# A change to a kernel

A Trainium2 kernel in raw Bass. Each change is traced through the code before it is run; then its result is given, and at the end why.

## The inputs

From the reference program:

~~~python
kernel_name = 'mk_macaron_d2_jaxref_r4_a6fd8c'
~~~

The reference program's inputs, by name, type and shape:

~~~text
L0_attn_hidden_states: float32 [2, 2048, 256]
L0_attn_in_proj_w: float32 [1024, 256]
L0_attn_conv_w: float32 [512, 1, 4]
L0_attn_conv_b: float32 [512]
L0_attn_x_proj_w: float32 [96, 512]
L0_attn_dt_proj_w: float32 [512, 64]
L0_attn_dt_proj_b: float32 [512]
L0_attn_dt_ln_w: float32 [64]
L0_attn_b_ln_w: float32 [16]
L0_attn_c_ln_w: float32 [16]
L0_attn_A_log: float32 [512, 16]
L0_attn_D: float32 [512]
L0_attn_out_proj_w: float32 [256, 512]
L0_ffn_W_exp: float32 [256, 1024]
L0_ffn_b_exp: float32 [1024]
L0_ffn_up_weights: float32 [10, 512, 2, 2]
L0_ffn_up_bias: float32 [1024]
L0_ffn_down_weights: float32 [10, 512, 2, 2]
L0_ffn_W_con: float32 [1024, 256]
L0_ffn_b_con: float32 [256]
L0_ffn_down_bias: float32 [256]
L1_attn_w_qkv: float32 [768, 256]
L1_attn_w_out: float32 [256, 256]
L1_ffn_gate_w: float32 [8, 256]
L1_ffn_fc1_w: float32 [8, 1024, 256]
L1_ffn_fc1_b: float32 [8, 1, 1024]
L1_ffn_fc2_w: float32 [8, 1024, 256]
L1_ffn_fc2_b: float32 [8, 1, 256]
~~~

## The kernel

This version passes the check below. Parts that the changes do not touch are left out, as marked.

~~~python
from contextlib import ExitStack
import concourse.bass as bass
from concourse import mybir
F32 = mybir.dt.float32
BF16 = mybir.dt.bfloat16
F32R = mybir.dt.float32r
I32 = mybir.dt.int32
ALU = mybir.AluOpType
ACT = mybir.ActivationFunctionType
AX = mybir.AxisListType
P = 128
BATCH, SEQ, D = 2, 2048, 256
TOK = BATCH * SEQ
KD = D // P
BLK = 512
NBLK = TOK // BLK
TPB = BLK // P
# ... lines 18 to 23 left out
INNER, STATE, TAPS, RANK = 512, 16, 4, 64
IB = INNER // P
XD = RANK + 2 * STATE
# ... lines 27 to 31 left out
QT = SEQ // P
# ... lines 33 to 37 left out
class Room:
    def __init__(self, nc, ctx, tag):
        self.nc, self.ctx, self.tag = nc, ctx, tag
    def sb(self, name, shape, dt=F32):
        return self.ctx.enter_context(self.nc.sbuf_tensor(f"{self.tag}_{name}", shape, dt))
    def ps(self, name, shape, dt=F32):
        return self.ctx.enter_context(self.nc.psum_tensor(f"{self.tag}_{name}", shape, dt))
    def sem(self, name):
        sem = self.nc.alloc_semaphore(f"{self.tag}_{name}")
        Room.sems.append(sem)
        return sem
# ... lines 49 to 53 left out
def tiles(dram, i, n=TPB):
    return dram[bass.ds(i * (n * P), n * P), :].rearrange("(j p) d -> p j d", p=P)
# ... lines 56 to 62 left out
def ln_vector(nc, dve, i, x, xn, stat, mv, s, n=TPB):
    ops = 3 * n + 2
    dve.wait_ge(s["x_loaded"], 16 * (i + 1))
# ... lines 66 to 72 left out
    nc.vector.tensor_scalar(mv[:, 0:n, 1], mv[:, 0:n, 1], LN_EPS, None, ALU.add).then_inc(s["ln"], 1)
    dve.wait_ge(s["rstd_ready"], i + 1)
    dve.wait_ge(s["xT_ps_ready"], KD * i)
    for j in range(n):
        nc.vector.tensor_scalar(xn[:, j, :], x[:, j, :], mv[:, j, 0:1], s["rstd"][:, j:j + 1],
                                ALU.subtract, ALU.mult).then_inc(s["ln"], 1)
# ... lines 79 to 82 left out
def ln_transpose(nc, pe, i, xn, xT_ps, ident, s, n=TPB):
    pe.wait_ge(s["ln"], (i + 1) * (3 * n + 2))
    pe.wait_ge(s["xT_ready"], KD * i)
    for k in range(KD):
        for j in range(n):
            t = nc.tensor.transpose(xT_ps[k][:, j * P:(j + 1) * P], xn[:, j, k * P:(k + 1) * P], ident[:])
        t.then_inc(s["xT_ps_ready"], 1)
def ln_high(nc, act, i, xT, xT_ps, s, used, count):
    for k in range(KD):
        act.wait_ge(s["xT_ps_ready"], KD * i + k + 1)
# ... lines 93 to 98 left out
def ln_room(r, n=TPB, split=True):
# ... lines 100 to 108 left out
    s = {k: r.sem(k) for k in ("x_loaded", "ln", "rstd_ready", "xT_ps_ready", "xT_high_ready", "xT_ready")}
    s["rstd"] = r.sb("rstd", [P, n])
    return x, xn, stat, mv, xT_ps, xT, s
def fold_block(nc, g, a):
    with ExitStack() as ctx:
# ... lines 114 to 124 left out
        base_in = r.sem("base_in")
        const_in = r.sem("const_in")
        w_in = [[r.sem(f"w_{n}_in{b}") for b in range(2)] for n in ("up", "down")]
        dv = r.sem("dv")
        rows = r.sem("rows")
        turned = r.sem("turned")
        biased = r.sem("biased")
        taken = r.sem("taken")
# ... lines 133 to 135 left out
        def _(sp):
# ... lines 137 to 139 left out
            for st in range(STAGES):
                for m, name in enumerate(("up_w", "down_w")):
# ... lines 142 to 144 left out
                    sp.dma_start(w[m][st % 2][:], a[name][st, :].partition_broadcast(P)).then_inc(w_in[m][st % 2], 16)
# ... lines 146 to 156 left out
        def _(dve):
            dve.wait_ge(base_in, 48)
            for st in range(STAGES):
                for m in range(2):
                    s = 2 ** st if m == 0 else 2 ** (STAGES - 1 - st)
                    dve.wait_ge(w_in[m][st % 2], 16 * (st // 2 + 1))
                    for k in range(KD):
# ... lines 164 to 168 left out
                        for i in range(2):
                            nc.vector.tensor_tensor(q[i], wi[:, i], si[:, i:i + 1].to_broadcast(list(q[i].shape)),
                                                    ALU.mult).then_inc(dv, 1)
                        dve.wait_ge(dv, n0 + 2)
                        nc.vector.tensor_tensor(do, q[0], q[1], ALU.add).then_inc(dv, 1)
# ... lines 174 to 176 left out
            nc.vector.tensor_tensor(con_bias[:, 0, :], con_bias[:, 0, :], con_bias[:, 1, :], ALU.add).then_inc(dv, 1)
            dve.wait_ge(dv, STAGES * PER + 2)
            nc.vector.tensor_scalar(g["half_bias"][:], con_bias[:, 0, :], 0.5, None, ALU.mult).then_inc(dv, 1)
# ... lines 180 to 182 left out
        def _(pool):
# ... lines 184 to 186 left out
            for st in range(STAGES):
                pool.wait_ge(w_in[0][st % 2], 16 * (st // 2 + 1))
# ... lines 189 to 192 left out
                for i in range(2):
                    nc.gpsimd.tensor_tensor(q[i], wi[:, i], si[:, i:i + 1].to_broadcast(list(q[i].shape)),
                                            ALU.mult).then_inc(rows, 1)
                pool.wait_ge(rows, st * 3 + 2)
                nc.gpsimd.tensor_tensor(do, q[0], q[1], ALU.add).then_inc(rows, 1)
            pool.wait_ge(rows, STAGES * 3)
            pool.wait_ge(const_in, 80)
            nc.gpsimd.tensor_tensor(row[1][:], row[0][:], up_bias[:], ALU.add).then_inc(rows, 1)
# ... lines 201 to 227 left out
def ffn_block(nc, tag, g, x_in, x_out):
    with ExitStack() as ctx:
# ... lines 230 to 238 left out
        w_high, w_low = r.sem("w_high"), r.sem("w_low")
        h_ps = [r.ps(f"h_ps{i}", [P, BLK]) for i in range(3)]
        y_ps = [r.ps(f"y_ps{i}", [P, BLK])[:, 0:D] for i in range(3)]
        xb_ready, h_ps_ready, hid_ready, low_ready, y_ps_ready, y_ready, stored = (
            r.sem(n) for n in ("xb_ready", "h_ps_ready", "hid_ready", "low_ready", "y_ps_ready", "y_ready", "stored"))
        block = ctx.enter_context(nc.Block())
        LAST = NBLK - 1
        @block.sync
        def _(sp):
            def load(i):
                sp.dma_start(x[:], tiles(x_in, i)).then_inc(s["x_loaded"], 16)
            def store(i):
                sp.wait_ge(y_ready, TPB * (i + 1))
                sp.dma_start(tiles(x_out, i), y[:]).then_inc(stored, 16)
# ... lines 253 to 259 left out
            sp.wait_ge(stored, 16 * NBLK)
        @block.gpsimd
        def _(pool):
            def biased(i):
                pool.wait_ge(s["x_loaded"], 16 * (i + 1))
                pool.wait_ge(y_ready, TPB * i)
                nc.gpsimd.tensor_tensor(xb[:], x[:], g["half_bias"][:].unsqueeze(1).to_broadcast([P, TPB, D]),
                                        ALU.add).then_inc(xb_ready, 1)
# ... lines 268 to 271 left out
        def _(dve):
            def take_y(i):
                dve.wait_ge(xb_ready, i + 1)
                dve.wait_ge(stored, 16 * i)
                for j in range(TPB):
                    dve.wait_ge(y_ps_ready, TPB * i + j + 1)
                    nc.vector.scalar_tensor_tensor(out=y[:, j, :], in0=y_ps[j % 3], scalar=0.5,
                                                   in1=xb[:, j, :], op0=ALU.mult, op1=ALU.add)\
                        .then_inc(y_ready, 1)
# ... lines 281 to 297 left out
        def _(act):
            def take_xT(i):
                ln_high(nc, act, i, xT, xT_ps, s, h_ps_ready, FM * i)
            def gelu(i):
                act.wait_ge(low_ready, FM * i)
                act.wait_ge(y_ps_ready, TPB * i)
                for m in range(FM):
                    act.wait_ge(h_ps_ready, FM * i + m + 1)
                    for h in (hid_high, hid):
                        nc.scalar.activation(h[:, m, :], h_ps[m % 3][:], ACT.Gelu, bias=g["b_up"][:, m:m + 1],
                                             scale=1.0).then_inc(hid_ready, 1)
# ... lines 309 to 311 left out
            with act.Fori(0, LAST) as i:
# ... lines 313 to 316 left out
        def _(pe):
# ... lines 318 to 325 left out
            def down(i):
                for j in range(TPB):
                    pe.wait_ge(y_ready, TPB * i + max(j - 2, 0))
# ... lines 329 to 336 left out
            with pe.Fori(0, LAST) as i:
# ... lines 338 to 342 left out
def inproj_block(nc, g, a, x_in, proj_T):
    with ExitStack() as ctx:
# ... lines 345 to 352 left out
        w_in, w_high, w_low, p_ps_ready, o_ready, padded = (
            r.sem(n) for n in ("w_in", "w_high", "w_low", "p_ps_ready", "o_ready", "padded"))
        stored = [r.sem(f"stored{h}") for h in range(2)]
        block = ctx.enter_context(nc.Block())
        LAST = NBLK - 1
        BPB = NBLK // BATCH
        PARTS = [(0, BPB, 0), (BPB, LAST, 1)]
        @block.sync
        def _(sp):
            out3 = proj_T.rearrange("(k p) t -> p k t", p=P)
            def load(i):
                sp.dma_start(x[:], tiles(x_in, i)).then_inc(s["x_loaded"], 16)
            def store(i, b):
                for h in range(2):
                    sp.wait_ge(o_ready, NM * i + (h + 1) * IB)
                    sp.dma_start(out3[:, h * IB:(h + 1) * IB, bass.ds(i * BLK + (b * (TAPS - 1) + 1), BLK)], o[h][:])\
                        .then_inc(stored[h], 16)
            load(0)
            sp.dma_start(w[:], a["in_proj_T"].rearrange("(k p) n -> p k n", p=P)).then_inc(w_in, 16)
# ... lines 372 to 376 left out
            for lo, hi, b in PARTS:
                with sp.Fori(lo, hi) as i:
# ... lines 379 to 383 left out
            sp.wait_ge(stored[0], 16 * NBLK)
            sp.wait_ge(stored[1], 16 * NBLK)
        @block.gpsimd
        def _(pool):
            with pool.Fori(0, NBLK) as i:
                ln_gpsimd(nc, pool, i, mv, s)
        @block.vector
        def _(dve):
# ... lines 392 to 395 left out
            with dve.Fori(1, NBLK) as i:
# ... lines 397 to 399 left out
        def _(act):
            def take_xT(i):
                ln_high(nc, act, i, xT, xT_ps, s, p_ps_ready, NM * i)
            def take(i):
                for m in range(NM):
                    if m % IB == 0:
                        act.wait_ge(stored[m // IB], 16 * i)
# ... lines 407 to 411 left out
                    t.then_inc(o_ready, 1)
            act.wait_ge(w_in, 16)
            nc.scalar.copy(ws[0][:], w[:]).then_inc(w_high, 1)
            take_xT(0)
            with act.Fori(0, LAST) as i:
# ... lines 417 to 420 left out
        def _(pe):
            def project(i):
                pe.wait_ge(s["xT_ready"], KD * (i + 1))
                for m in range(NM):
                    pe.wait_ge(o_ready, NM * i + max(m - 3, 0))
# ... lines 426 to 431 left out
            with pe.Fori(0, LAST) as i:
                project(i)
                ln_transpose(nc, pe, i + 1, xn, xT_ps, g["ident"], s)
            project(LAST)
def mamba_block(nc, g, a, x_in, proj_T, bc_T, x_out):
    with ExitStack() as ctx:
        r = Room(nc, ctx, "mam")
        QS = 4
        NQ = STATE // QS
        NG = NQ * IB
        conv_w = r.sb("conv_w", [P, IB, TAPS])
        conv_b = r.sb("conv_b", [P, IB])
        diag = r.sb("diag", [P, IB, TAPS, P])
        w_x = r.sb("w_x", [P, IB, XD])
        w_dt = r.sb("w_dt", [RANK, INNER])
        b_dt = r.sb("b_dt", [P, IB])
        ln_w = r.sb("ln_w", [XD, 1])
        skip = r.sb("skip", [P, IB])
        keep = r.sb("keep", [P, NBLK + 1])
        w_out = r.sb("w_out", [P, IB, D])
        hs = r.sb("hs", [P, IB, BLK + TAPS - 1])
        u = [r.sb(f"u{b}", [P, IB, BLK]) for b in range(2)]
# ... lines 454 to 462 stand in the diff
        Bq = [r.sb(f"Bq{b}", [P, QS, BLK]) for b in range(2)]
        Cq = [r.sb(f"Cq{b}", [P, QS, BLK]) for b in range(2)]
        dA = [r.sb(f"dA{b}", [P, QS, BLK]) for b in range(2)]
        dBu = [r.sb(f"dBu{b}", [P, QS, BLK]) for b in range(2)]
# ... lines 467 to 481 stand in the diff
        LAST = NBLK - 1
        NORM = 9
# ... lines 484 to 489 stand in the diff
                eng.wait_ge(s[name], value)
        def all_steps(eng, step, end):
            step(0, 0, True, False)
            with eng.Fori(0, (NBLK - 2) // 2) as i:
                step(i * 2 + 1, 1, False, False)
                step(i * 2 + 2, 0, False, False)
            step(LAST, LAST % 2, False, True)
            if end:
                end()
        @block.sync
        def _(sp):
            BPB = NBLK // BATCH
            def load_hs(n, b):
                wait(sp, "conv_ps_ready", IB * n)
                sp.dma_start(hs[:], proj3[:, 0:IB, bass.ds(n * BLK + b * (TAPS - 1), BLK + TAPS - 1)])\
                    .then_inc(s["hs_in"], 16)
            def load_quad(c, quad):
                G = c * NG + (quad - 2) * IB
                b = quad % 2
                rows = bc_T[quad * QS:quad * QS + QS, bass.ds(c * BLK + BLK, BLK)]
                wait(sp, "dBu_ready", G + IB)
                sp.dma_start(Bq[b][:], rows.partition_broadcast(P)).then_inc(B_in[b], 16)
                rows = bc_T[STATE + quad * QS:STATE + quad * QS + QS, bass.ds(c * BLK + BLK, BLK)]
                wait(sp, "hC_ready", G + IB)
                sp.dma_start(Cq[b][:], rows.partition_broadcast(P)).then_inc(C_in[b], 16)
            def store_bc(n):
                sp.wait_ge(s["xdT_ready"], n + 1)
# ... lines 517 to 539 stand in the diff
            for dst, name in ((conv_b, "conv_b"), (b_dt, "dt_bias"), (skip, "D")):
                sp.dma_start(dst[:], a[name]).then_inc(s["w_in"], 16)
            sp.dma_start(w_dt[:], a["dt_proj_T"]).then_inc(s["w_in"], 16)
            sp.dma_start(ln_w[:], a["xd_ln_w"]).then_inc(s["w_in"], 16)
            sp.dma_start(keep[:], a["keep"]).then_inc(s["w_in"], 16)
            load_hs(0, 0)
            store_bc(0)
# ... lines 547 to 559 stand in the diff
        def _(pool):
            def norms(n):
# ... lines 562 to 596 stand in the diff
            def take_xdT(n):
                act.wait_ge(s["xT_ps_ready"], n + 1)
# ... lines 599 to 645 stand in the diff
                dve.wait_ge(s["norm"], NORM * n + 5)
                nc.vector.tensor_scalar(ms[:, 0, :], ms[:, 0, :], 1.0 / RANK, RMS_EPS, ALU.mult, ALU.add)\
                    .then_inc(s["norm"], 1)
                nc.vector.tensor_scalar(ms[:, 1:3, :], ms[:, 1:3, :], 1.0 / STATE, RMS_EPS, ALU.mult, ALU.add)\
                    .then_inc(s["norm"], 1)
            def scale(n):
                dve.wait_ge(s["rms_ready"], n + 1)
                nc.vector.tensor_tensor(xd[:, :, 0:RANK], xd[:, :, 0:RANK],
                                        rms[:, 0, :].unsqueeze(2).to_broadcast([P, TPB, RANK]), ALU.mult)\
                    .then_inc(s["norm"], 1)
# ... lines 656 to 677 stand in the diff
                    dve.wait_ge(s["dBu_ready"], G + 1)
                    wait(dve, "y_summed", G - 1)
                    wait(dve, "kept", G)
                    for m in range(QS):
                        dve.wait_ge(s["dA_ready"], QS * G + m + 1)
                        nc.vector.tensor_tensor_scan(hb[:, m, :], dA[gi % 2][:, m, :], dBu[gi % 2][:, m, :],
                                                     h_last[:, gi, m:m + 1], ALU.mult, ALU.add)\
                            .then_inc(s["scanned"], 1)
                    dve.wait_ge(s["scanned"], QS * (G + 1))
                    nc.vector.tensor_tensor(h_last[:, gi, :], hb[:, :, BLK - 1], keep[:, bass.ds(c + 1, 1)]
                                            .to_broadcast([P, QS]), ALU.mult).then_inc(s["kept"], 1)
                    dve.wait_ge(s["kept"], G + 1)
# ... lines 690 to 707 stand in the diff
                for tap in range(TAPS):
                    nc.vector.tensor_scalar(diag[:, k, tap, :], g["ident"][:], conv_w[:, k, tap:tap + 1], None,
                                            ALU.mult).then_inc(s["diags"], 1)
# ... lines 711 to 735 stand in the diff
                                             start=(k == 0), stop=(k == IB - 1))
                t.then_inc(s["xd_ps_ready"], 1)
            def turn(n):
                pe.wait_ge(s["norm"], NORM * (n + 1))
                wait(pe, "xdT_ready", n)
# ... lines 741 to 763 stand in the diff
                for gi in range(NG):
                    k, quad, G = gi % IB, gi // IB, c * NG + gi
                    pe.wait_ge(s["hC_ready"], G + 1)
                    if quad == 0:
                        wait(pe, "y_ready", FIN * (IB * (c - 1) + k) + 1)
                    for m in range(QS):
# ... lines 770 to 791 stand in the diff
        stat = r.sb("stat", [P, NT, 6])
        mv = r.sb("mv", [P, NT + 1, 2])
        rstd = r.sb("rstd", [P, NT])
        xT = [r.sb(f"xT{b}", [P, KD, BLK]) for b in range(2)]
        w = r.sb("w", [P, KD, NE])
        x = r.sb("x", [P, NT, D])
        logits = r.sb("logits", [P, NT, NE])
        e = r.sb("e", [P, NT, NE])
        t = r.sb("t", [P, NT, NE])
        hot = r.sb("hot", [P, TOPK, NT, NE])
        best = r.sb("best", [P, TOPK, NT])
        m = r.sb("m", [P, NT])
        rank = r.sb("rank", [P, NE])
        first_slot = r.sb("first_slot", [P, NE])
        outside = r.sb("outside", [P, TOPK, NT])
        earlier = r.sb("earlier", [P, P])
        ones = r.sb("ones", [P, P])
        total = r.sb("total", [P, TOPK, NT, NE])
        upto = r.sb("upto", [P, TOPK, NT, NE])
        place = r.sb("place", [P, NT, NE])
        loc = r.sb("loc", [P, NT])
        slot = r.sb("slot", [P, NT])
        fits = r.sb("fits", [P, TOPK, NT])
# ... lines 815 to 819 left out
        x_loaded = [r.sem(f"x{i}_loaded") for i in range(NBLK)]
        (w_in, stats, rstds, normed, xT_full, xT_taken, l_full, l_taken, cleared, rt, exped, chosen, counted, placed,
         scattered) = (r.sem(n) for n in ("w_in stats rstds normed xT_full xT_taken l_full l_taken cleared rt "
# ... lines 823 to 826 left out
        def wait(eng, sem, value):
            if not (isinstance(value, int) and value <= 0):
                eng.wait_ge(sem, value)
        @block.sync
        def _(sp):
            for i in range(2):
                sp.dma_start(x[:, i * TPB:(i + 1) * TPB, :], tiles(x_in, i)).then_inc(x_loaded[i], 16)
            for dst, name in ((rank[:], "rank"), (first_slot[:], "first_slot"),
                              (outside[:].rearrange("p j t -> p (j t)"), "outside"),
                              (earlier[:], "earlier"), (ones[:], "ones")):
                sp.dma_start(dst, a[name]).then_inc(w_in, 16)
            sp.dma_start(w[:], a["gate_T"].rearrange("(k p) e -> p k e", p=P)).then_inc(w_in, 16)
            for i in range(2, NBLK):
                sp.dma_start(x[:, i * TPB:(i + 1) * TPB, :], tiles(x_in, i)).then_inc(x_loaded[i], 16)
# ... lines 841 to 844 left out
        def _(pool):
            for i in range(NBLK):
# ... lines 847 to 850 left out
            for j in range(TOPK):
                pool.wait_ge(placed, j + 1)
                for i in range(NT):
                    nc.gpsimd.indirect_dma_start(
                        out=slots_dram, out_offset=bass.IndirectOffsetOnAxis(ap=put[:, j, i:i + 1], axis=0),
# ... lines 856 to 859 left out
        def _(dve):
            def statistics(i):
                mine = range(i * TPB, (i + 1) * TPB)
                dve.wait_ge(x_loaded[i], 16)
# ... lines 864 to 871 left out
                nc.vector.tensor_scalar(var, var, LN_EPS, None, ALU.add).then_inc(stats, 1)
            def normalise(i):
                dve.wait_ge(rstds, i + 1)
                for j in range(i * TPB, (i + 1) * TPB):
                    ins = nc.vector.tensor_scalar(x[:, j, :], x[:, j, :], mv[:, j, 0:1], rstd[:, j:j + 1],
                                                  ALU.subtract, ALU.mult)
# ... lines 878 to 882 left out
            for i in range(NBLK):
                if i + 1 < NBLK:
# ... lines 885 to 888 left out
            take_logits(NBLK - 2)
            take_logits(NBLK - 1)
# ... lines 891 to 897 left out
            def choose(j):
                done(nc.vector.tensor_reduce(best[:, j, :], e[:], AX.X, ALU.max))
                done(nc.vector.tensor_tensor(t[:], e[:], over(best[:, j, :], NT), ALU.is_equal))
                done(nc.vector.tensor_tensor(t[:], t[:], rank[:].unsqueeze(1).to_broadcast([P, NT, NE]), ALU.mult))
# ... lines 902 to 904 left out
            def place_all(j):
                dve.wait_ge(counted, 2 * (j + 1))
                done(nc.vector.tensor_copy(total[:, j], total_ps[j]))
                for ex in range(NE):
                    start = upto[:, 0, NT - 1, ex:ex + 1] if j else 0.0
                    ins = nc.vector.tensor_tensor_scan(upto[:, j, :, ex], ones[:, 0:NT], total[:, j, :, ex], start,
                                                       ALU.mult, ALU.add)
# ... lines 912 to 914 left out
                done(nc.vector.tensor_tensor(place[:], place[:], before_ps[j], ALU.add))
                done(nc.vector.tensor_tensor(place[:], place[:], hot[:, j], ALU.mult))
                done(nc.vector.tensor_reduce(loc[:], place[:], AX.X, ALU.add))
                done(nc.vector.tensor_tensor(place[:], hot[:, j], first_slot[:].unsqueeze(1)
                                             .to_broadcast([P, NT, NE]), ALU.mult))
                done(nc.vector.tensor_reduce(slot[:], place[:], AX.X, ALU.add))
                done(nc.vector.tensor_tensor(slot[:], slot[:], loc[:], ALU.add))
                done(nc.vector.tensor_scalar(fits[:, j], loc[:], float(CAP), None, ALU.is_lt))
                done(nc.vector.tensor_tensor(slot[:], slot[:], fits[:, j], ALU.mult))
                done(nc.vector.tensor_copy(g["take"][:, j * NT:(j + 1) * NT], slot[:]))
                done(nc.vector.tensor_scalar(loc[:], fits[:, j], -1.0, 1.0, ALU.mult, ALU.add))
                done(nc.vector.tensor_tensor(loc[:], loc[:], outside[:, j], ALU.mult))
                done(nc.vector.tensor_tensor(loc[:], loc[:], slot[:], ALU.add))
                nc.vector.tensor_copy(put[:, j], loc[:]).then_inc(placed, 1)
            dve.wait_ge(l_taken, NBLK)
            dve.wait_ge(w_in, W_IN)
# ... lines 931 to 933 left out
            done(nc.vector.tensor_reduce(m[:], e[:], AX.X, ALU.add))
            done(nc.vector.reciprocal(m[:], m[:]))
            done(nc.vector.tensor_tensor(e[:], e[:], over(m[:], NT), ALU.mult))
# ... lines 937 to 959 left out
        def _(pe):
            def turn(i):
# ... lines 962 to 968 left out
            def gate(i):
# ... lines 970 to 976 left out
            pe.wait_ge(w_in, W_IN)
# ... lines 978 to 986 left out
def expert_block(nc, tag, g, a, slots_dram, done_dram):
    with ExitStack() as ctx:
# ... lines 989 to 1006 left out
        s = {n: r.sem(n) for n in names}
# ... lines 1008 to 1013 left out
        def _(sp):
            w1_v = a["fc1_T"].rearrange("(k p) n -> p k n", p=P)
            w2_v = a["fc2"].rearrange("(m p) d -> p m d", p=P)
            def load_w1(e):
                on(sp, "w1_split", e)
                sp.dma_start(w1[:], w1_v[:, :, bass.ds(e * EH, EH)]).then_inc(s["w1_in"], 16)
            def load_w2(e):
                on(sp, "w2_split", e)
                sp.dma_start(w2[:], w2_v[:, bass.ds(e * EM, EM), :]).then_inc(s["w2_in"], 16)
            def load_b1(e):
                on(sp, "hid_ready", 2 * EM * HPE * e)
                sp.dma_start(b1[:], a["b1"][bass.ds(e * P, P), :]).then_inc(s["b1_in"], 16)
            def load_b2(e):
                on(sp, "y_ready", TPB * HPE * e)
                sp.dma_start(b2[:], a["b2"][bass.ds(e * D, D)].partition_broadcast(P)).then_inc(s["b2_in"], 16)
            def load_x(i):
                on(sp, "xT_ps_ready", KD * i)
                sp.dma_start(x[:], tiles(slots_dram, i)).then_inc(s["x_in"], 16)
            def store(i):
                sp.wait_ge(s["y_ready"], TPB * (i + 1))
                sp.dma_start(tiles(done_dram, i), y[:]).then_inc(s["stored"], 16)
# ... lines 1035 to 1051 left out
            sp.wait_ge(s["stored"], 16 * STEPS)
# ... lines 1053 to 1072 left out
        def _(pe):
            def turn(i):
                pe.wait_ge(s["x_in"], 16 * (i + 1))
                on(pe, "xT_ready", KD * i)
                for k in range(KD):
# ... lines 1078 to 1080 left out
                    t.then_inc(s["xT_ps_ready"], 1)
# ... lines 1082 to 1115 left out
        def _(act):
            def high_xT(i):
                for k in range(KD):
                    act.wait_ge(s["xT_ps_ready"], KD * i + k + 1)
# ... lines 1120 to 1141 left out
        def _(dve):
# ... lines 1143 to 1150 left out
            def take_y(i, e):
                dve.wait_ge(s["b2_in"], 16 * (e + 1))
                on(dve, "stored", 16 * i)
                for j in range(TPB):
                    dve.wait_ge(s["y_ps_ready"], TPB * i + j + 1)
                    nc.vector.tensor_tensor(y[:, j, :], y_ps[j % 3], b2[:], ALU.add).then_inc(s["y_ready"], 1)
# ... lines 1157 to 1168 left out
def combine_block(nc, tag, g, x_in, done_dram, x_out):
    with ExitStack() as ctx:
# ... lines 1171 to 1174 left out
        x_loaded = [r.sem(f"x_loaded{b}") for b in range(2)]
        stored = [r.sem(f"stored{b}") for b in range(2)]
        fetched = [r.sem(f"fetched{b}") for b in range(NB)]
        added = r.sem("added")
        block = ctx.enter_context(nc.Block())
        @block.sync
        def _(sp):
            def load(i):
                if i >= 2:
                    sp.wait_ge(stored[i % 2], 16 * (i // 2))
                sp.dma_start(x[i % 2][:], tiles(x_in, i)).then_inc(x_loaded[i % 2], 16)
            load(0)
            load(1)
            for i in range(NBLK):
                sp.wait_ge(added, 2 * TPB * (i + 1))
                sp.dma_start(tiles(x_out, i), x[i % 2][:]).then_inc(stored[i % 2], 16)
                if i + 2 < NBLK:
                    load(i + 2)
            for b in range(2):
                sp.wait_ge(stored[b], 16 * (NBLK // 2))
# ... lines 1195 to 1206 left out
        def _(dve):
            for i in range(NT):
                b, t = i // TPB % 2, i % TPB
                dve.wait_ge(x_loaded[b], 16 * (i // TPB // 2 + 1))
                dve.wait_ge(fetched[i % NB], 32 * (i // NB + 1))
                for j in range(TOPK):
# ... lines 1213 to 1215 left out
                    nc.vector.scalar_tensor_tensor(out=x[b][:, t, :], in0=got[j][i % NB][:],
                                                   scalar=g["share"][:, c:c + 1], in1=x[b][:, t, :],
                                                   op0=ALU.mult, op1=ALU.add).then_inc(added, 1)
# ... lines 1219 to 1221 left out
def qkv_block(nc, g, a, qkv, x_in):
    with ExitStack() as ctx:
# ... lines 1224 to 1230 left out
        w_in, w_high, w_low, qk_full, qk_taken, v_full, v_taken, padded = (
            r.sem(n) for n in ("w_in", "w_high", "w_low", "qk_full", "qk_taken", "v_full", "v_taken", "padded"))
        block = ctx.enter_context(nc.Block())
        LAST = NBLK - 1
        BPB = NBLK // BATCH
# ... lines 1236 to 1238 left out
        def _(sp):
            sp.dma_start(x[:], tiles(x_in, 0)).then_inc(s["x_loaded"], 16)
            for name, t in w.items():
                sp.dma_start(t[:], a[name].rearrange("(k p) n -> p k n", p=P)).then_inc(w_in, 16)
            with sp.Fori(0, LAST) as i:
                sp.wait_ge(s["ln"], LN_OPS * (i + 1))
                sp.dma_start(x[:], tiles(x_in, i + 1)).then_inc(s["x_loaded"], 16)
# ... lines 1246 to 1272 left out
        def _(act):
# ... lines 1274 to 1281 left out
            act.wait_ge(w_in, 16 * 3)
# ... lines 1283 to 1317 left out
def attend_block(nc, g, a, qkv, x_in, x_out):
    with ExitStack() as ctx:
# ... lines 1320 to 1328 left out
        xr = r.sb("xr", [P, D])
# ... lines 1330 to 1357 left out
        s = {n: r.sem(n) for n in names}
        block = ctx.enter_context(nc.Block())
        LAST = NT - 1
        N_IN = 7
        def wait(eng, name, value):
            if not (isinstance(value, int) and value <= 0):
                eng.wait_ge(s[name], value)
# ... lines 1365 to 1376 left out
        def _(sp):
# ... lines 1378 to 1383 left out
            for dst, src in ((hmask[:], a["hmask"]), (identb[:], a["identb"]), (ones[0:1, :], a["ones_row"]),
# ... lines 1385 to 1387 left out
                sp.dma_start(dst, src).then_inc(s["w_in"], 16)
            def tile(t, p, b):
                wait(sp, "o_ready", t)
                sp.dma_start(xr[:], x_in[bass.ds(t * P, P), :]).then_inc(s["xr_in"], 16)
                if not is_first(t):
                    sp.dma_start(x_out[bass.ds((t - 1) * P, P), :], o[:]).then_inc(s["stored"], 16)
            all_tiles(sp, tile)
            sp.wait_ge(s["o_ready"], NT)
            sp.dma_start(x_out[LAST * P:NT * P, :], o[:]).then_inc(s["stored"], 16)
# ... lines 1397 to 1470 left out
                nc.vector.tensor_tensor(o[:], T_ps[1][:, 0:D], xr[:], ALU.add).then_inc(s["o_ready"], 1)
# ... lines 1472 to 1550 left out
        def _(pe):
# ... lines 1552 to 1562 left out
            def scores(t, p, b, gr):
                first = isinstance(t, int) and t % QT == 0
# ... lines 1565 to 1625 left out
            def project_out(t, last):
                pe.wait_ge(s["OT_taken"], t + 1)
                if not last:
                    pe.wait_ge(s["PT1_taken"], (t + 1) * NGR + 3)
                for k in range(KD):
                    m = nc.tensor.matmul(T_ps[1][:, 0:D], OT[:, k, :], wo_T[:, k, :],
                                         start=(k == 0), stop=(k == KD - 1))
                m.then_inc(s["out_ready"], 1)
# ... lines 1634 to 1638 left out
            def tile(t, p, b):
                last = is_last(t)
# ... lines 1641 to 1730 left out
    before = np.where((col >= row) | (col % SPARSE == 0), 0, NEG)
# ... lines 1732 to 1739 left out
        earlier=(row < col).astype(f32), ones=np.ones((P, P), f32),
# ... lines 1741 to 1759 left out
~~~

## The check

Each version is built for the chip and then run in the instruction-level simulator with its race detector on. The run must end, and the outputs must be finite and agree with the reference within bounds. A version can fail by a data race, a semaphore race, a deadlock, NaN or inf, wrong values, a read of memory that it has not written, or a refusal by the build. The simulator fills memory that was never written with NaN and refuses most reads of bytes that still belong to an earlier tile.

## Change 1, to the kernel above

~~~diff
--- before.py
+++ after.py
@@ -454,9 +454,9 @@
         dt = [r.sb(f"dt{b}", [P, IB, BLK]) for b in range(2)]
         dtu = [r.sb(f"dtu{b}", [P, IB, BLK]) for b in range(2)]
         soft = r.sb("soft", [P, IB, BLK])
-        gate = r.sb("gate", [P, IB, BLK])
+        gate = [r.sb(f"gate{b}", [P, IB, BLK]) for b in range(2)]
         xd = r.sb("xd", [P, TPB, XD])
-        xsq = r.sb("xsq", [P, TPB, XD])
+        xsq = soft[:].rearrange("p k t -> p (k t)")[:, 0:TPB * XD].rearrange("p (j f) -> p j f", j=TPB)
         ms = r.sb("ms", [P, 3, TPB])
         rms = r.sb("rms", [P, 3, TPB])
         xdT = r.sb("xdT", [XD, BLK])
@@ -467,15 +467,15 @@
         h = [r.sb(f"h{b}", [P, QS, BLK]) for b in range(2)]
         h_last = r.sb("h_last", [P, NG, QS])
         xr = r.sb("xr", [P, TPB, D])
-        o = r.sb("o", [P, TPB, D])
         y_ps = [r.ps(f"y_ps{k}", [P, BLK]) for k in range(IB)]
         rot_ps = [r.ps(f"rot_ps{k}", [P, BLK]) for k in range(2)]
         xd_ps = r.ps("xd_ps", [P, TPB, P])
         xT_ps = r.ps("xT_ps", [P, BLK])
-        names = ("w_in hs_in gate_in x_loaded conv_ps_ready u_ready xd_ps_ready norm rms_ready xT_ps_ready "
+        names = ("w_in hs_in x_loaded conv_ps_ready u_ready xd_ps_ready norm rms_ready xT_ps_ready "
                  "xdT_ready bc_stored dt_ps_ready softened dtu_ready dA_ready dBu_ready scanned kept hC_ready "
                  "y_summed y_ready o_ps_ready o_ready stored diags").split()
         s = {n: r.sem(n) for n in names}
+        gate_in = [r.sem(f"gate_in{b}") for b in range(2)]
         B_in = [r.sem(f"B_in{b}") for b in range(2)]
         C_in = [r.sem(f"C_in{b}") for b in range(2)]
         block = ctx.enter_context(nc.Block())
@@ -484,6 +484,9 @@
         SOFT = 2 * IB + 2
         FIN = 2
         W_IN = 16 * 9
+        out_ps = [xd_ps[:].rearrange("p j f -> p (j f)")[:, j * D:(j + 1) * D] for j in range(2)]
+        AT = dict(conv=(0, 1, 3, 4), out=(2, 10), silu=(3, 6), x_proj=5, norms=6, pool_norms=8, scale=7, turn=7,
+                  xdT=9, dt_proj=(8, 9), soften=(10, 11), soft_exp=11, soft_log=12, take_out=(4, 12))
         proj3 = proj_T.rearrange("(k p) t -> p k t", p=P)
         def wait(eng, name, value):
             if not (isinstance(value, int) and value <= 0):
@@ -517,23 +520,25 @@
                 sp.dma_start(bc_T[:, bass.ds(n * BLK + BLK, BLK)], xdT[RANK:XD, :]).then_inc(s["bc_stored"], 16)
             def store_out(c):
                 sp.wait_ge(s["o_ready"], TPB * (c + 1))
-                sp.dma_start(tiles(x_out, c), o[:]).then_inc(s["stored"], 16)
-            def step(c, q, first, last, b, bn):
-                if not last:
-                    load_hs(c + 1, bn)
-                wait(sp, "y_ready", FIN * IB * c)
-                sp.dma_start(gate[:], proj3[:, IB:2 * IB, bass.ds(c * BLK + b * (TAPS - 1) + 1, BLK)])\
-                    .then_inc(s["gate_in"], 16)
+                sp.dma_start(tiles(x_out, c), xr[:]).then_inc(s["stored"], 16)
+            def step(c):
+                b = c // BPB
+                if c < LAST:
+                    load_hs(c + 1, (c + 1) // BPB)
+                wait(sp, "o_ps_ready", TPB * (c - 1))
+                sp.dma_start(gate[c % 2][:], proj3[:, IB:2 * IB, bass.ds(c * BLK + b * (TAPS - 1) + 1, BLK)])\
+                    .then_inc(gate_in[c % 2], 16)
                 load_quad(c, 2)
-                if not first:
-                    store_out(c - 1)
-                wait(sp, "o_ready", TPB * c)
-                sp.dma_start(xr[:], tiles(x_in, c)).then_inc(s["x_loaded"], 16)
                 load_quad(c, 3)
-                if not last:
+                if c < LAST:
                     store_bc(c + 1)
                     sp.wait_ge(s["bc_stored"], 16 * (c + 2))
                     load_quad(c + 1, 0)
+                if c:
+                    store_out(c - 1)
+                    sp.wait_ge(s["stored"], 16 * c)
+                sp.dma_start(xr[:], tiles(x_in, c)).then_inc(s["x_loaded"], 16)
+                if c < LAST:
                     load_quad(c + 1, 1)
             for dst, name in ((conv_w, "conv_w"), (w_x, "x_proj_T"), (w_out, "out_proj_T")):
                 sp.dma_start(dst[:], a[name].rearrange("(k p) n -> p k n", p=P)).then_inc(s["w_in"], 16)
@@ -547,13 +552,8 @@
             sp.wait_ge(s["bc_stored"], 16)
             load_quad(0, 0)
             load_quad(0, 1)
-            step(0, 0, True, False, 0, 0)
-            with sp.Fori(1, BPB - 1) as c:
-                step(c, 0, False, False, 0, 0)
-            step(BPB - 1, 0, False, False, 0, 1)
-            with sp.Fori(BPB, LAST) as c:
-                step(c, 0, False, False, 1, 1)
-            step(LAST, 0, False, True, 1, 1)
+            for c in range(NBLK):
+                step(c)
             store_out(LAST)
             sp.wait_ge(s["stored"], 16 * NBLK)
         @block.gpsimd
@@ -562,35 +562,40 @@
                 pool.wait_ge(s["norm"], NORM * n + 7)
                 nc.gpsimd.tensor_tensor(rms[:].rearrange("p g j -> p (g j)"), ms[:].rearrange("p g j -> p (g j)"),
                                         g["minus_half"][:, 0:3 * TPB], ALU.pow).then_inc(s["rms_ready"], 1)
-            def make_dt(n, p):
-                pool.wait_ge(s["softened"], SOFT * (n + 1))
-                nc.gpsimd.tensor_tensor(dt[p][:], dt[p][:], soft[:], ALU.add).then_inc(s["dtu_ready"], 1)
-                wait(pool, "dBu_ready", NG * (n - 1))
-                pool.wait_ge(s["dtu_ready"], 2 * n + 1)
-                nc.gpsimd.tensor_tensor(dtu[p][:], dt[p][:], u[p][:], ALU.mult).then_inc(s["dtu_ready"], 1)
+            def make_dt(n, p, k):
+                if k == 0:
+                    pool.wait_ge(s["softened"], SOFT * (n + 1))
+                    wait(pool, "dBu_ready", NG * (n - 1))
+                nc.gpsimd.tensor_tensor(dt[p][:, k, :], dt[p][:, k, :], soft[:, k, :], ALU.add)\
+                    .then_inc(s["dtu_ready"], 1)
+                pool.wait_ge(s["dtu_ready"], 2 * (IB * n + k) + 1)
+                nc.gpsimd.tensor_tensor(dtu[p][:, k, :], dt[p][:, k, :], u[p][:, k, :], ALU.mult)\
+                    .then_inc(s["dtu_ready"], 1)
             def step(c, q, first, last):
                 for gi in range(NG):
                     k, quad, G = gi % IB, gi // IB, c * NG + gi
                     if gi % IB == 0:
                         pool.wait_ge(B_in[quad % 2], 16 * (2 * c + quad // 2 + 1))
-                    if gi == 0:
-                        pool.wait_ge(s["dtu_ready"], 2 * (c + 1))
+                    if quad == 0:
+                        pool.wait_ge(s["dtu_ready"], 2 * (IB * c + k + 1))
                     wait(pool, "scanned", QS * (G - 1))
                     nc.gpsimd.tensor_tensor(dBu[gi % 2][:], Bq[quad % 2][:],
                                             dtu[q][:, k:k + 1, :].to_broadcast([P, QS, BLK]), ALU.mult)\
                         .then_inc(s["dBu_ready"], 1)
-                    if gi == 7 and not last:
+                    if gi == AT["pool_norms"] and not last:
                         norms(c + 1)
-                    if gi == 13 and not last:
-                        make_dt(c + 1, 1 - q)
+                    if gi >= NG - IB and not last:
+                        make_dt(c + 1, 1 - q, gi - (NG - IB))
             norms(0)
-            make_dt(0, 0)
+            for k in range(IB):
+                make_dt(0, 0, k)
             all_steps(pool, step, None)
         @block.scalar
         def _(act):
-            def make_u(n, p):
-                wait(act, "o_ps_ready", TPB * (n - 1))
-                for k in range(IB):
+            def make_u(n, p, half):
+                if half == 0:
+                    wait(act, "y_ready", FIN * IB * (n - 1))
+                for k in (2 * half, 2 * half + 1):
                     act.wait_ge(s["conv_ps_ready"], IB * n + k + 1)
                     nc.scalar.activation(u[p][:, k, :], rot_ps[k % 2][:], ACT.Silu, bias=conv_b[:, k:k + 1],
                                          scale=1.0).then_inc(s["u_ready"], 1)
@@ -599,47 +604,63 @@
                 wait(act, "dt_ps_ready", IB * n)
                 wait(act, "bc_stored", 16 * n)
                 nc.scalar.activation(xdT[:], xT_ps[0:XD, :], ACT.Copy, scale=ln_w[:, 0:1]).then_inc(s["xdT_ready"], 1)
-            def softplus(n, p):
-                wait(act, "dtu_ready", 2 * n)
-                for k in range(IB):
+            def soften(n, p, half):
+                if half == 0:
+                    wait(act, "dtu_ready", 2 * IB * n)
+                    act.wait_ge(s["norm"], NORM * n + 5)
+                for k in (2 * half, 2 * half + 1):
                     act.wait_ge(s["dt_ps_ready"], IB * n + k + 1)
                     nc.scalar.activation(soft[:, k, :], rot_ps[k % 2][:], ACT.Abs, bias=b_dt[:, k:k + 1], scale=1.0)\
                         .then_inc(s["softened"], 1)
                     nc.scalar.activation(dt[p][:, k, :], rot_ps[k % 2][:], ACT.Relu, bias=b_dt[:, k:k + 1], scale=1.0)\
                         .then_inc(s["softened"], 1)
+            def soft_exp(n):
                 act.wait_ge(s["softened"], SOFT * n + 2 * IB)
                 nc.scalar.activation(soft[:], soft[:], ACT.Exp, scale=-1.0).then_inc(s["softened"], 1)
+            def soft_log(n):
                 act.wait_ge(s["softened"], SOFT * n + 2 * IB + 1)
                 nc.scalar.activation(soft[:], soft[:], ACT.Ln, bias=1.0).then_inc(s["softened"], 1)
             def step(c, q, first, last):
                 for gi in range(NG):
                     k, quad, G = gi % IB, gi // IB, c * NG + gi
-                    if gi == 0:
-                        act.wait_ge(s["dtu_ready"], 2 * (c + 1))
+                    if quad == 0:
+                        act.wait_ge(s["dtu_ready"], 2 * (IB * c + k) + 1)
                     wait(act, "scanned", QS * (G - 1))
                     for m in range(QS):
                         n = quad * QS + m
                         nc.scalar.activation(dA[gi % 2][:, m, :], dt[q][:, k, :], ACT.Exp,
                                              scale=g["neg_A"][:, k, n:n + 1]).then_inc(s["dA_ready"], 1)
-                    if gi == 3 and not last:
-                        make_u(c + 1, 1 - q)
-                    if gi == 9 and not last:
+                    if last:
+                        continue
+                    for half in range(2):
+                        if gi == AT["silu"][half]:
+                            make_u(c + 1, 1 - q, half)
+                        if gi == AT["soften"][half]:
+                            soften(c + 1, 1 - q, half)
+                    if gi == AT["xdT"]:
                         take_xdT(c + 1)
-                    if gi == 11 and not last:
-                        softplus(c + 1, 1 - q)
+                    if gi == AT["soft_exp"]:
+                        soft_exp(c + 1)
+                    if gi == AT["soft_log"]:
+                        soft_log(c + 1)
             act.wait_ge(s["w_in"], W_IN)
-            make_u(0, 0)
+            make_u(0, 0, 0)
+            make_u(0, 0, 1)
             take_xdT(0)
-            softplus(0, 0)
+            soften(0, 0, 0)
+            soften(0, 0, 1)
+            soft_exp(0)
+            soft_log(0)
             all_steps(act, step, None)
         @block.vector
         def _(dve):
             def norms(n):
                 dve.wait_ge(s["xd_ps_ready"], n + 1)
                 wait(dve, "xT_ps_ready", n)
+                wait(dve, "dtu_ready", 2 * IB * n)
                 nc.vector.tensor_copy(xd[:], xd_ps[:, :, 0:XD]).then_inc(s["norm"], 1)
                 dve.wait_ge(s["norm"], NORM * n + 1)
-                nc.vector.tensor_tensor(xsq[:], xd[:], xd[:], ALU.mult).then_inc(s["norm"], 1)
+                nc.vector.tensor_tensor(xsq, xd[:], xd[:], ALU.mult).then_inc(s["norm"], 1)
                 dve.wait_ge(s["norm"], NORM * n + 2)
                 for i, (lo, hi) in enumerate(((0, RANK), (RANK, RANK + STATE), (RANK + STATE, XD))):
                     nc.vector.tensor_reduce(ms[:, i, :], xsq[:, :, lo:hi], AX.X, ALU.add).then_inc(s["norm"], 1)
@@ -656,22 +677,21 @@
                 bc = xd[:, :, RANK:XD].rearrange("p j (g n) -> p j g n", g=2)
                 nc.vector.tensor_tensor(bc, bc, rms[:, 1:3, :].rearrange("p g j -> p j g").unsqueeze(3)
                                         .to_broadcast([P, TPB, 2, STATE]), ALU.mult).then_inc(s["norm"], 1)
-            def finish(c, q, k):
+            def finish(c, q, k, half):
                 dve.wait_ge(s["y_summed"], NG * c + NG - IB + k + 1)
                 nc.vector.scalar_tensor_tensor(out=u[q][:, k, :], in0=u[q][:, k, :], scalar=skip[:, k:k + 1],
                                                in1=y_ps[k][:], op0=ALU.mult, op1=ALU.add).then_inc(s["y_ready"], 1)
                 dve.wait_ge(s["y_ready"], FIN * (IB * c + k) + 1)
-                dve.wait_ge(s["gate_in"], 16 * (c + 1))
-                nc.vector.tensor_tensor(u[q][:, k, :], u[q][:, k, :], gate[:, k, :], ALU.mult)\
+                dve.wait_ge(gate_in[q], 16 * (half + 1))
+                nc.vector.tensor_tensor(gate[q][:, k, :], u[q][:, k, :], gate[q][:, k, :], ALU.mult)\
                     .then_inc(s["y_ready"], 1)
-            def take_out(c):
+            def take_out(c, pair):
                 dve.wait_ge(s["x_loaded"], 16 * (c + 1))
-                wait(dve, "stored", 16 * c)
-                for j in range(TPB):
+                for j in (2 * pair, 2 * pair + 1):
                     dve.wait_ge(s["o_ps_ready"], TPB * c + j + 1)
-                    nc.vector.tensor_tensor(o[:, j, :], rot_ps[j % 2][:, 0:D], xr[:, j, :], ALU.add)\
+                    nc.vector.tensor_tensor(xr[:, j, :], out_ps[j % 2], xr[:, j, :], ALU.add)\
                         .then_inc(s["o_ready"], 1)
-            def step(c, q, first, last):
+            def step(c, q, first, last, half):
                 for gi in range(NG):
                     k, quad, G = gi % IB, gi // IB, c * NG + gi
                     hb = h[gi % 2]
@@ -690,18 +710,25 @@
                     dve.wait_ge(C_in[quad % 2], 16 * (2 * c + quad // 2 + 1))
                     nc.vector.tensor_tensor(hb[:], hb[:], Cq[quad % 2][:], ALU.mult).then_inc(s["hC_ready"], 1)
                     if gi == 0 and not first:
-                        finish(c - 1, 1 - q, IB - 1)
-                    if gi == 3 and not first:
-                        take_out(c - 1)
-                    if gi == 6 and not last:
+                        finish(c - 1, 1 - q, IB - 1, half if q else half - 1)
+                    for pair in range(2):
+                        if gi == AT["take_out"][pair] and not first:
+                            take_out(c - 1, pair)
+                    if gi == AT["norms"] and not last:
                         norms(c + 1)
-                    if gi == 8 and not last:
+                    if gi == AT["scale"] and not last:
                         scale(c + 1)
                     if gi >= NG - 3:
-                        finish(c, q, gi - (NG - 3))
-            def end():
-                finish(LAST, LAST % 2, IB - 1)
-                take_out(LAST)
+                        finish(c, q, gi - (NG - 3), half)
+            def steps():
+                step(0, 0, True, False, 0)
+                with dve.Fori(0, (NBLK - 2) // 2) as i:
+                    step(i * 2 + 1, 1, False, False, i)
+                    step(i * 2 + 2, 0, False, False, i + 1)
+                step(LAST, LAST % 2, False, True, LAST // 2)
+                finish(LAST, LAST % 2, IB - 1, LAST // 2)
+                take_out(LAST, 0)
+                take_out(LAST, 1)
             dve.wait_ge(s["w_in"], W_IN)
             nc.vector.memset(h_last[:], 0.0).then_inc(s["diags"], 1)
             for k in range(IB):
@@ -711,25 +738,23 @@
             dve.wait_ge(s["diags"], 1 + IB * TAPS)
             norms(0)
             scale(0)
-            all_steps(dve, step, end)
+            steps()
         @block.tensor
         def _(pe):
-            def convolve(n):
+            def convolve(n, k):
                 pe.wait_ge(s["hs_in"], 16 * (n + 1))
-                for k in range(IB):
-                    if k >= 2:
-                        pe.wait_ge(s["u_ready"], IB * n + k - 1)
-                    else:
-                        wait(pe, "o_ready", TPB * (n - 1))
-                    if k < 2:
-                        wait(pe, "softened", SOFT * n)
-                    for tap in range(TAPS):
-                        t = nc.tensor.matmul(rot_ps[k % 2][:], diag[:, k, tap, :], hs[:, k, tap:tap + BLK],
-                                             start=(tap == 0), stop=(tap == TAPS - 1))
-                    t.then_inc(s["conv_ps_ready"], 1)
+                if k >= 2:
+                    pe.wait_ge(s["u_ready"], IB * n + k - 1)
+                else:
+                    wait(pe, "softened", SOFT * n)
+                for tap in range(TAPS):
+                    t = nc.tensor.matmul(rot_ps[k % 2][:], diag[:, k, tap, :], hs[:, k, tap:tap + BLK],
+                                         start=(tap == 0), stop=(tap == TAPS - 1))
+                t.then_inc(s["conv_ps_ready"], 1)
             def project_x(n, p):
                 pe.wait_ge(s["u_ready"], IB * (n + 1))
                 wait(pe, "norm", NORM * (n - 1) + 1)
+                wait(pe, "o_ready", TPB * (n - 2) + 2)
                 for j in range(TPB):
                     for k in range(IB):
                         t = nc.tensor.matmul(xd_ps[:, j, 0:XD], u[p][:, k, j * P:(j + 1) * P], w_x[:, k, :],
@@ -741,23 +766,23 @@
                 for j in range(TPB):
                     t = nc.tensor.transpose(xT_ps[0:XD, j * P:(j + 1) * P], xd[:, j, :], g["ident"][:])
                 t.then_inc(s["xT_ps_ready"], 1)
-            def project_dt(n):
+            def project_dt(n, half):
                 pe.wait_ge(s["xdT_ready"], n + 1)
-                for k in range(IB):
+                for k in (2 * half, 2 * half + 1):
                     if k < 2:
                         pe.wait_ge(s["u_ready"], IB * n + k + 3)
                     else:
                         pe.wait_ge(s["softened"], SOFT * n + 2 * (k - 1))
                     nc.tensor.matmul(rot_ps[k % 2][:], w_dt[:, k * P:(k + 1) * P], xdT[0:RANK, :],
                                      start=True, stop=True).then_inc(s["dt_ps_ready"], 1)
-            def project_out(c, q, last=False):
+            def project_out(c, q, pair, last=False):
                 pe.wait_ge(s["y_ready"], FIN * IB * (c + 1))
-                for j in range(TPB):
-                    if not last and j < 2:
-                        pe.wait_ge(s["softened"], SOFT * (c + 2))
-                    wait(pe, "o_ready", TPB * c + max(j - 1, 0))
+                if not last:
+                    pe.wait_ge(s["norm"], NORM * (c + 1 + pair) + 1)
+                wait(pe, "o_ready", TPB * c + 2 * pair)
+                for j in (2 * pair, 2 * pair + 1):
                     for k in range(IB):
-                        t = nc.tensor.matmul(rot_ps[j % 2][:, 0:D], u[q][:, k, j * P:(j + 1) * P], w_out[:, k, :],
+                        t = nc.tensor.matmul(out_ps[j % 2], gate[q][:, k, j * P:(j + 1) * P], w_out[:, k, :],
                                              start=(k == 0), stop=(k == IB - 1))
                     t.then_inc(s["o_ps_ready"], 1)
             def step(c, q, first, last):
@@ -770,22 +795,30 @@
                         t = nc.tensor.matmul(y_ps[k][:], g["ident"][:], h[gi % 2][:, m, :],
                                              start=(quad == 0 and m == 0), stop=(quad == NQ - 1 and m == QS - 1))
                     t.then_inc(s["y_summed"], 1)
-                    if gi == 1 and not first:
-                        project_out(c - 1, 1 - q)
-                    if gi == 2 and not last:
-                        convolve(c + 1)
-                    if gi == 5 and not last:
+                    for pair in range(2):
+                        if gi == AT["out"][pair] and not first:
+                            project_out(c - 1, 1 - q, pair, last and pair == 1)
+                    if last:
+                        continue
+                    if gi in AT["conv"]:
+                        convolve(c + 1, AT["conv"].index(gi))
+                    if gi == AT["x_proj"]:
                         project_x(c + 1, 1 - q)
-                    if gi == 8 and not last:
+                    if gi == AT["turn"]:
                         turn(c + 1)
-                    if gi == 10 and not last:
-                        project_dt(c + 1)
+                    for half in range(2):
+                        if gi == AT["dt_proj"][half]:
+                            project_dt(c + 1, half)
             pe.wait_ge(s["diags"], 1 + IB * TAPS)
-            convolve(0)
+            for k in range(IB):
+                convolve(0, k)
             project_x(0, 0)
             turn(0)
-            project_dt(0)
-            all_steps(pe, step, lambda: project_out(LAST, LAST % 2, True))
+            project_dt(0, 0)
+            project_dt(0, 1)
+            all_steps(pe, step, None)
+            project_out(LAST, LAST % 2, 0, True)
+            project_out(LAST, LAST % 2, 1, True)
 def route_block(nc, tag, g, a, x_in, slots_dram):
     with ExitStack() as ctx:
         r = Room(nc, ctx, tag)
~~~

### Trace

1. The diff, hunk by hunk.
 - `gate` becomes two buffers; `xsq` becomes a view of `soft`; `o` is dropped; `gate_in` becomes two semaphores.
 - `out_ps` holds two views of `xd_ps`, and `AT` is a table of slots.
 - Sync: `step(c)` is unrolled. The store is taken from `xr`, and the `xr` load comes after `stored`.
 - Pool: `make_dt` runs per k, and the waits on `dtu_ready` are rescaled.
 - Scalar: `make_u` and `soften` run in halves; the Exp and Ln steps are split off.
 - Vector: `norms` gets a `dtu_ready` wait. `finish` writes `gate[q]`. `take_out` runs in pairs, reads `out_ps` and writes `xr`.
 - Tensor: convolve runs per k, `project_dt` in halves, `project_out` in pairs into `out_ps`, and `project_x` gains an `o_ready` wait.

2. Gate slots. Is `gate[c % 2]` overwritten while still in use? The load waits for `o_ps_ready` >= 4(c-1), so every `project_out(c-2)` is complete. For c=2 that is 4, all of block 0. In `finish`, step c=1 (i=0, q=1) calls `finish(0, 0, 3, half=0)`, which waits for `gate_in[0]` >= 16. Step c=2 has half=1 and finishes block 1 with half-1=0, so `gate_in[1]` >= 16. c=7 has half 3, so `gate_in[1]` >= 64, and block 6 waits for `gate_in[0]` >= 64. Four loads go to each semaphore, so the counts match.

3. `soft` shared with `xsq`. `norms(n)` waits for `dtu_ready` >= 2*IB*n = 8n, when all adds that read `soft` for n-1 are complete. `soften(n)` waits for `norm` >= 9n+5, the three reduces that read `xsq`. The view takes 4*96 = 384 of 2048 floats. Both directions are ordered.

4. `xr` used in place. Sync stores block c-1 after `o_ready` >= 4c, waits for `stored` >= 16c, then loads block c. `take_out(c)` waits for `x_loaded` >= 16(c+1). For c=1: store 0, stored 16, load 1, and x_loaded reaches 32. That holds.

5. `make_dt` counts. Each k adds 2, so after k of block n the add stands at 2(4n+k)+1 and the multiply at +2. Scalar waits for the first and Pool's dBu for the second. `u[p]` is rewritten by `make_u(c+1)` after `y_ready` >= 8c, which is `finish(c-1, 3)` at DVE gi 0. `project_out` now reads `gate`, so no PE read of `u` is left open there.

6. Can the new slots deadlock? A middle step:
 - PE gi 3 (conv k=2) waits for `u_ready` from act gi 3, which needs only scans through gi 1.
 - PE gi 5 `project_x` waits for silu half 1 at act gi 6, which needs scans through gi 4. DVE gi 4 needs y_summed through gi 2, and its `take_out` pair 0 needs PE gi 2. All come earlier.
 - DVE gi 7 `scale` waits for Pool gi 8, which needs scans through gi 6. PE gi 7 `turn` waits for DVE gi 7.
 - PE gi 8 `project_dt` waits for act gi 9, which needs scans through gi 7. PE gi 9 waits for act gi 10, which needs scans through gi 8.
 - Pool gi 12 waits for Ln at act gi 12, which needs scans through gi 10.
 - Sync: `store_out(c-1)` waits for DVE gi 12, after quad 3 was loaded. `load_quad(c+1, 1)` comes after it.
 
 No cycle appears.

7. `xd_ps` between `project_x` and `project_out`. `project_out(c, 0)` waits for `norm` >= 9(c+1)+1, the copy of xd for c+1. Pair 1 waits for 9(c+2)+1, after the next block's copy. `project_x(n)` waits for `o_ready` >= 4(n-2)+2, so pair 0 of n-2 has been taken. The last step has no x_proj, and its pair 1 rightly skips the norm wait. The two uses are ordered.

8. The two halves of `out_ps` against each other. `xd_ps` is [128, 4, 128] fp32, so 512 floats = 2048 bytes per partition, one PSUM bank. `out_ps[0]` is columns 0-255 and `out_ps[1]` columns 256-511 of that bank, on all 128 partitions. Previously `rot_ps[0]` and `rot_ps[1]` were separate full-bank tensors.

9. Is DVE's read of `out_ps[0]` ordered with PE's write of `out_ps[1]`? PE waits once per pair: `wait(pe, "o_ready", TPB * c + 2 * pair)`, then `for j in (2 * pair, 2 * pair + 1):` issues four matmuls for j and `t.then_inc(s["o_ps_ready"], 1)`. There is no wait between j=0 and j=1. DVE has `dve.wait_ge(s["o_ps_ready"], TPB * c + j + 1)` and at once reads `out_ps[j % 2]`. For c=0, j=0 the wait is for 1, met as the first four matmuls end, while the four matmuls into columns 256-511 follow directly.

10. Does another wait hold DVE until j=1 is done? In the loop `take_out` pair 0 comes at DVE gi 4. The latest PE progress DVE has awaited by then is `y_summed` >= G-1, that is gi 2, whose increment precedes `project_out` of gi 2. So j=1 is not covered. Pair 1 has PE at gi 10 and DVE at gi 12, whose `y_summed` wait reaches gi 10, again before `project_out`. The slack of two slots may often separate them in time, but gives no order.

11. The tail. After `all_steps`, PE runs `project_out(LAST, 1, 0, True)`, held by `y_ready` >= 64, which DVE's last `finish` gives. DVE then goes straight to `take_out(LAST, 0)`, whose `x_loaded` >= 128 is the only other wait. Once block 7's `xr` is in, DVE waits for `o_ps_ready` >= 29, and starts reading the bank exactly while PE runs the j=1 matmuls. Pair 1 repeats this at 31 against j=3. The Trainium skill's PSUM page says TensorE writing and VectorE reading one bank on one quadrant at the same time collide, disjoint columns included, and that guarding must be by bank. The columns do not overlap, but the bank is shared.

12. Space. `gate` adds 8192 bytes per partition, while `xsq` (1536) and `o` (4096) go, a growth of 2560 bytes. The full sum rests on lines left out. Operands are legal: Pool touches SBUF only, and each DVE instruction has at most one PSUM input.

13. Weighing. Slot counts, the shared `soft`, the in-place `xr` and the slot order hold. The unclosed access is the read of `out_ps[0]` beside PE's write of `out_ps[1]` in one bank. It is unordered in every step and overlaps almost surely in the tail. The forecast is a PSUM bank conflict reported as a data race.

Verdict before the run: it fails with a data race (chance of passing: 14 in 100).

### Result

The version failed with a data race.

~~~text
PsumBankConflict: PSUM bank conflict (core 0): DVE READ(mam_xd_ps) and the earlier PE WRITE(mam_xd_ps) both use PSUM bank 6, partitions 0-31, and nothing orders them: the earlier instruction is PE instruction #1860 and engine DVE is only synchronized with PE instructions through #1856.
Prior Instruction I-5094 :  PE Matmult out=[dt.float32@mam_xd_ps_set+256:[[512, 128], [1, 256]]] in=[dt.float32@mam_w_out_set+768:[[1024, 128], [1, 256]], dt.float32@mam_gate0_set+1664:[[2048, 128], [1, 128]]] start_tensor_calc=False stop_tensor_calc=True tile_size=(128, 128) tile_position=(0, 0)  update:S[mam_o_ps_ready]++1
Current Instruction I-3568 : DVE TensorTensor wait:S[mam_o_ps_ready]>=R[DVE_tmp_3565] out=[dt.float32@mam_xr_set:[[1024, 128], [1, 256]]] in=[dt.float32@mam_xd_ps_set:[[512, 128], [1, 256]], dt.float32@mam_xr_set:[[1024, 128], [1, 256]]] op=AluOpType.add  update:S[mam_o_ready]++1
~~~

## Why change 1 failed

Another version passed the same check. Against the failing version:

~~~diff
--- before.py
+++ after.py
@@ -687,8 +687,8 @@
                     .then_inc(s["y_ready"], 1)
             def take_out(c, pair):
                 dve.wait_ge(s["x_loaded"], 16 * (c + 1))
+                dve.wait_ge(s["o_ps_ready"], TPB * c + 2 * pair + 2)
                 for j in (2 * pair, 2 * pair + 1):
-                    dve.wait_ge(s["o_ps_ready"], TPB * c + j + 1)
                     nc.vector.tensor_tensor(xr[:, j, :], out_ps[j % 2], xr[:, j, :], ALU.add)\
                         .then_inc(s["o_ready"], 1)
             def step(c, q, first, last, half):
~~~

`out_ps` cuts `xd_ps`, [128, 4, 128] fp32 or 2048 bytes a partition, into columns 0-255 and 256-511. Both halves therefore lie in one PSUM bank, bank 6 in the message.

`project_out` waits once per pair, then issues four matmuls for each j, with `t.then_inc(s["o_ps_ready"], 1)` after each fourth. `take_out` reads `out_ps[0]` as soon as the first increment arrives.

The message matches. DVE is synchronized through PE #1856, and the conflicting write is #1860, four later. I-5094 writes `xd_ps` at +256 from `w_out` +768 (k = 3) and `gate0` +1664 = 3*512 + 128 (k = 3, j = 1). I-3568 reads `xd_ps` from offset 0. The columns are disjoint; the bank is shared and nothing orders the two.

The kernel before the change had the same per-j wait, but j = 0 and j = 1 went to `rot_ps[0]` and `rot_ps[1]`, separate [P, BLK] fp32 tensors of a full bank each.

The repair waits for `TPB * c + 2 * pair + 2`, so both outputs are complete before the first read. PE's next pair already waits for `o_ready`. That cures the order.

The deciding rule, guard by bank and quadrant, stands in the Trainium skill's PSUM page and in the message. By that page, accesses that overlap raise `PSUM_COLLISION` and corrupt reads, disjoint columns included, so on a chip the run would end in that error, mostly with wrong values read, when the two meet in time (not run).

The trace in hindsight. The forecast was right. Steps 8 to 10 decided it: one bank for both halves, one wait per pair on PE, and no later PE progress that DVE has awaited. The recount agrees: at DVE gi 4 the `y_summed` wait of G-1 reaches gi 2, whose increment precedes `project_out` there. 

The message settles the doubt left in step 10. Its wait value is held in a register and its stationary operand is `gate0`, so the reported pair lies in the loop, in an odd step, not in the tail of step 11. The tail has the same fault by the code, but the message does not name it. The passing version removes both, since both go through `take_out`. Its pass also agrees with the closings of steps 2 to 7 and 12.

To carry over. When outputs that had a PSUM bank each are packed as column halves of one bank, check that the reader of the first half waits until the matmuls into the second half are complete, or that those matmuls wait for the reader, because the hazard goes by bank and quadrant and not by column.
